# Reordered quantisation and first hidden-layer products: input integers, the first gate/up group on the tensor engine, Pool's scale and third input chunk, and the split of the second hidden chunk

A Trainium2 kernel in raw Bass, reviewed for correctness before it was run.

## The reference

~~~python
import numpy as np
import jax
import jax.numpy as jnp
def _softmax(x, axis=-1):
    return jax.nn.softmax(x, axis=axis)
def _gelu(x):
    return jax.nn.gelu(x, approximate=True)
def _silu(x):
    return jax.nn.silu(x)
def _sigmoid(x):
    return jax.nn.sigmoid(x)
def _layernorm(x, axis=-1, eps=1e-05):
    m = jnp.mean(x, axis=axis, keepdims=True)
    v = jnp.var(x, axis=axis, keepdims=True)
    return (x - m) / jnp.sqrt(v + eps)
def _scatter_add(tgt, idx, src, axis=0):
    return tgt.at[idx].add(src)
def _segment_sum(src, seg, n):
    return jax.ops.segment_sum(src, seg, n)
kernel_name = 'mk_flamingo_gated_d1_seqx_r4_978543'
def setup_inputs(seed: int=0):
    np.random.seed(seed)
    _w = jnp.asarray
    def _rec_inputs():
        import jax
        import jax.numpy as jnp
        _rk = jax.random.key(seed)
        x = 7.22e-05 + 1 * jax.random.normal(jax.random.fold_in(_rk, 1), (8, 256, 256), jnp.float32)
        _lenS = 256 - jax.random.randint(jax.random.fold_in(_rk, 7), (8,), 0, max(1, 256 // 4) + 1, jnp.int32)
        _lenS2 = 256 - jax.random.randint(jax.random.fold_in(_rk, 8), (8,), 0, max(1, 256 // 4) + 1, jnp.int32)
        _ctx_1024P = jax.random.normal(jax.random.fold_in(_rk, 11), (8, 16, 256), jnp.float32)
        _ctx_1024c = jax.random.dirichlet(jax.random.fold_in(_rk, 511), 0.3 * jnp.ones((16,), jnp.float32), (8, 256))
        _ctx_1024t = jnp.einsum('bsk,bkd->bsd', _ctx_1024c, _ctx_1024P)
        _ctx_1024t = _ctx_1024t * jax.lax.rsqrt(jnp.mean(jnp.square(_ctx_1024t)) + 1e-12) * 0.953939
        ctx_1024 = 4.13588e-05 + 0.999923 * (_ctx_1024t + 0.3 * jax.random.normal(jax.random.fold_in(_rk, 611), (8, 256, 256), jnp.float32))
        _g = jax.random.normal(jax.random.fold_in(_rk, 9001), (2, 1), jnp.float32)
        _g = jnp.sign(_g) * jnp.maximum(jnp.abs(_g), 1.0) + (_g == 0) * 1.0
        g_xattn = _g[0]
        g_ffn = _g[1]
        return (x, ctx_1024, g_xattn, g_ffn)
    x, ctx_1024, g_xattn, g_ffn = _rec_inputs()
    def _L0_xattn_setup():
        import jax, jax.numpy as jnp
        import numpy as np
        SEQD, EMBD, HEAD = (512, 256, 256)
        BATCH = 4
        key = jax.random.key(seed)
        ks = jax.random.split(key, 6)
        q = jax.random.normal(ks[0], (BATCH, SEQD, EMBD), dtype=jnp.float32)
        k = jax.random.normal(ks[1], (BATCH, SEQD, EMBD), dtype=jnp.float32)
        v = jax.random.normal(ks[2], (BATCH, SEQD, EMBD), dtype=jnp.float32)
        s = 1.0 / np.sqrt(EMBD)
        Wq = jax.random.uniform(ks[3], (HEAD, EMBD), jnp.float32, -s, s)
        Wk = jax.random.uniform(ks[4], (HEAD, EMBD), jnp.float32, -s, s)
        Wv = jax.random.uniform(ks[5], (HEAD, EMBD), jnp.float32, -s, s)
        return {'q': q, 'k': k, 'v': v, 'Wq': Wq, 'Wk': Wk, 'Wv': Wv}
    _L0_xattn_all = _L0_xattn_setup()
    _L0_xattn_in = {k: v for k, v in _L0_xattn_all.items() if k in ('Wq', 'Wk', 'Wv')}
    del _L0_xattn_all
    def _L0_ffn_setup():
        import jax, jax.numpy as jnp
        import numpy as np
        QMAX = 127.0
        def _ste_round(v):
            return v + jax.lax.stop_gradient(jnp.round(v) - v)
        def _act_fake_quant(x, clip_factor):
            scale = jax.nn.sigmoid(clip_factor) * jnp.max(jnp.abs(x)) / QMAX
            return jnp.clip(_ste_round(x / scale), -QMAX - 1.0, QMAX) * scale
        def _weight_fake_quant(w):
            scale = jnp.max(jnp.abs(w), axis=1, keepdims=True) / QMAX
            return jnp.clip(_ste_round(w / scale), -QMAX - 1.0, QMAX) * scale
        key = jax.random.key(seed)
        k1, k2, k3, k4 = jax.random.split(key, 4)
        B, S, H, I = (8, 2048, 256, 704)
        return {'x': jax.random.normal(k1, (B, S, H), dtype=jnp.float32), 'clip_x': jnp.full((1,), 4.0, dtype=jnp.float32), 'clip_down': jnp.full((1,), 4.0, dtype=jnp.float32), 'w_gate': jax.random.normal(k2, (I, H), dtype=jnp.float32) * 0.02, 'w_up': jax.random.normal(k3, (I, H), dtype=jnp.float32) * 0.02, 'w_down': jax.random.normal(k4, (H, I), dtype=jnp.float32) * 0.02}
    _L0_ffn_all = _L0_ffn_setup()
    _L0_ffn_in = {k: v for k, v in _L0_ffn_all.items() if k in ('clip_x', 'clip_down', 'w_gate', 'w_up', 'w_down')}
    del _L0_ffn_all
    return {'x': x, 'ctx_1024': ctx_1024, 'g_xattn': g_xattn, 'g_ffn': g_ffn, 'L0_xattn_Wq': _L0_xattn_in['Wq'], 'L0_xattn_Wk': _L0_xattn_in['Wk'], 'L0_xattn_Wv': _L0_xattn_in['Wv'], 'L0_ffn_clip_x': _L0_ffn_in['clip_x'], 'L0_ffn_clip_down': _L0_ffn_in['clip_down'], 'L0_ffn_w_gate': _L0_ffn_in['w_gate'], 'L0_ffn_w_up': _L0_ffn_in['w_up'], 'L0_ffn_w_down': _L0_ffn_in['w_down']}
def reference(x, ctx_1024, g_xattn, g_ffn, L0_xattn_Wq, L0_xattn_Wk, L0_xattn_Wv, L0_ffn_clip_x, L0_ffn_clip_down, L0_ffn_w_gate, L0_ffn_w_up, L0_ffn_w_down):
    import jax
    import jax.numpy as jnp
    def _L0_xattn_ref(q, k, v, Wq, Wk, Wv):
        import jax, jax.numpy as jnp
        import numpy as np
        SEQD, EMBD, HEAD = (512, 256, 256)
        BATCH = 4
        seqd = q.shape[1]
        qh = jnp.einsum('bse,he->bsh', q, Wq)
        kh = jnp.einsum('bse,he->bsh', k, Wk)
        vh = jnp.einsum('bse,he->bsh', v, Wv)
        scores = jnp.einsum('bqh,bkh->bqk', qh, kh) / jnp.sqrt(jnp.float32(HEAD))
        causal = jnp.tril(jnp.ones((seqd, seqd), dtype=bool))
        scores = jnp.where(causal, scores, -jnp.inf)
        probs = jax.nn.softmax(scores, axis=1)
        return jnp.einsum('bqk,bkh->bqh', probs, vh)
    def _L0_ffn_ref(x, clip_x, clip_down, w_gate, w_up, w_down):
        import jax, jax.numpy as jnp
        import numpy as np
        QMAX = 127.0
        def _ste_round(v):
            return v + jax.lax.stop_gradient(jnp.round(v) - v)
        def _act_fake_quant(x, clip_factor):
            scale = jax.nn.sigmoid(clip_factor) * jnp.max(jnp.abs(x)) / QMAX
            return jnp.clip(_ste_round(x / scale), -QMAX - 1.0, QMAX) * scale
        def _weight_fake_quant(w):
            scale = jnp.max(jnp.abs(w), axis=1, keepdims=True) / QMAX
            return jnp.clip(_ste_round(w / scale), -QMAX - 1.0, QMAX) * scale
        xq = _act_fake_quant(x, clip_x[0])
        gate = jnp.einsum('bsh,ih->bsi', xq, _weight_fake_quant(w_gate))
        up = jnp.einsum('bsh,ih->bsi', xq, _weight_fake_quant(w_up))
        h = _act_fake_quant(jax.nn.silu(gate) * up, clip_down[0])
        return jnp.einsum('bsi,hi->bsh', h, _weight_fake_quant(w_down))
    x = x + jnp.tanh(g_xattn[0]) * _L0_xattn_ref(_layernorm(x, axis=-1), ctx_1024, ctx_1024, L0_xattn_Wq, L0_xattn_Wk, L0_xattn_Wv)
    x = x + jnp.tanh(g_ffn[0]) * _L0_ffn_ref(_layernorm(x, axis=-1), L0_ffn_clip_x, L0_ffn_clip_down, L0_ffn_w_gate, L0_ffn_w_up, L0_ffn_w_down)
    return x
_drawn_inputs = setup_inputs
def setup_inputs(seed=0):
    import zlib
    import numpy as np
    out = dict(_drawn_inputs(seed))
    spreads = {}
    factors = {}
    for name, (base, spread) in spreads.items():
        noise = np.random.default_rng([zlib.crc32(name.encode()), seed]).standard_normal(out[name].shape)
        drawn = base * np.exp(spread * noise) if base else spread * noise
        out[name] = jnp.asarray(drawn.astype(out[name].dtype))
    for name, factor in factors.items():
        out[name] = (out[name] * factor).astype(out[name].dtype)
    return out
~~~

## The kernel before

This version passed the check below.

Parts that the change does not touch are left out, as marked.

~~~python
from contextlib import ExitStack
import concourse.bass as bass
from concourse import mybir
P = 128
F32 = mybir.dt.float32
BF16 = mybir.dt.bfloat16
I16 = mybir.dt.int16
ALU = mybir.AluOpType
ACT = mybir.ActivationFunctionType
AX = mybir.AxisListType
B, S, D, I = 8, 256, 256, 704
KT = D // P
QT = S // P
NT = B * QT
HALF = B * S // 2
CH = 512
FULL = I // P
REST = I - FULL * P
SLOTS = FULL + 1
WD_BLOCKS = FULL + 2
STEPS = NT // 2
LAST = B - 1
HQ_BUFS = 3
WIDE_FROM = 4
QMAX = 127.0
LN_EPS = 1e-5
MASKED = -1e30
SCORE_SCALE = float(D) ** -0.5
WARM_AT_START = 10
WARM_BEFORE_MAX = 2
WARM_AT_BARRIER2 = 7
FIRST_SLOTS = 6
SECOND_ACT_SLOTS = 7
THIRD_ACT_SLOTS = 7
def gated_block(nc, x, xc_in, wq_in, wk_in, wvT_in, scalars_in, wgu_in, wd_in, spread, out):
    assert S == 256 and D == 256 and REST == P // 2 and B == 8 and HALF == 2 * CH
    with ExitStack() as stack:
        def sb(name, shape, dt=F32):
            return stack.enter_context(nc.sbuf_tensor(name, shape, dt))
        def sem(name):
            return stack.enter_context(nc.semaphore(name))
        xs = sb("xs", [P, NT, D])
        shared = sb("shared", [P, (2 * FULL + 1) * HALF])
        XC = B * 2 * KT * S
        xc = shared[:, 0:XC].rearrange("p (b n t s) -> p b n t s", b=B, n=2, t=KT)
        wgu = shared[:, XC:XC + SLOTS * 2 * D].rearrange("p (s n d) -> p s n d", s=SLOTS, n=2)
        hid = shared[:].rearrange("p (s n) -> p s n", n=HALF)
        wq_sb = sb("wq_sb", [P, KT, D])
        wk_sb = sb("wk_sb", [P, KT, D])
        wvT = sb("wvT", [P, KT, D])
        wvT_g = sb("wvT_g", [P, KT, D])
        wd = sb("wd", [P, KT, WD_BLOCKS * P])
        scalars = sb("scalars", [P, 4])
        tanh_g = sb("tanh_g", [P, 2])
        exp_clip = sb("exp_clip", [P, 2])
        one_exp = sb("one_exp", [P, 2])
        sig_clip = sb("sig_clip", [P, 2])
        clip_scale = sb("clip_scale", [P, 2])
        ident = sb("ident", [P, P])
        ident_bf = sb("ident_bf", [P, P], BF16)
        causal = sb("causal", [P, S])
        dense = sb("dense", [P, CH], BF16)
        ones = sb("ones", [P, P])
        minus_half = sb("minus_half", [P, QT])
# ... lines 65 to 86 left out
        xn2 = sb("xn2", [P, NT, D])
        xn2T = sb("xn2T", [P, KT, CH])
        neg_mean = sb("neg_mean", [P, B, QT])
        neg_dev = sb("neg_dev", [P, 2 * QT, D])
# ... lines 91 to 102 left out
        wd_q = sb("wd_q", [P, KT, WD_BLOCKS * P], BF16)
        wguT = sb("wguT", [P, SLOTS, 2, KT, P], BF16)
        wdT = sb("wdT", [P, WD_BLOCKS, D], BF16)
        col_max = sb("col_max", [P, 2])
# ... lines 107 to 121 left out
        ps = stack.enter_context(nc.psum_tensor("ps", [P, 8, CH], F32))
        U, V0, V1, SC, AT, X2, RB, WT = range(8)
        VB = (V0, V1, WT, V0, V1, WT, V0, V1)
        TB = (U, V0, V1, SC, X2, WT, AT, RB)
        TURN_ORDER = (0, 1, 2, 4, 5, 3, 6, 7)
        def bank(n):
            return ps[:, n, :]
        def bank2(n):
# ... lines 130 to 240 left out
        X_GROUPS = ((0, 1), (1, 2), (2, 4), (4, 6), (6, 8))
# ... lines 242 to 245 left out
        def _(sp):
# ... lines 247 to 293 left out
            sp.wait_ge(stored, 16 * (STEPS + 1))
        @block.gpsimd
        def _(pool):
            nc.gpsimd.memset(dense[:], 1.0).then_inc(dense_set, 1)
            nc.gpsimd.memset(ones[:], 1.0).then_inc(ones_set, 1)
            nc.gpsimd.memset(ident[:], 0.0).then_inc(zeroed, 1)
            nc.gpsimd.memset(causal[:], 0.0).then_inc(zeroed, 1)
            nc.gpsimd.memset(minus_half[:], -0.5).then_inc(consts, 1)
            pool.wait_ge(zeroed, 2)
            nc.gpsimd.affine_select(out=ident[:], in_=ident[:], compare_op=ALU.not_equal, fill=1.0, base=0,
                                    pattern=[[-1, P]], channel_multiplier=1).then_inc(consts, 1)
            nc.gpsimd.affine_select(out=causal[:, 0:P], in_=causal[:, 0:P], compare_op=ALU.is_ge, fill=MASKED, base=0,
                                    pattern=[[1, P]], channel_multiplier=-1).then_inc(consts, 1)
            pool.wait_ge(consts, 3)
            nc.gpsimd.tensor_copy(ident_bf[:], ident[:]).then_inc(consts, 1)
            nc.gpsimd.memset(xfactor[:], 1.0).then_inc(factors_set, 1)
            def inverse_deviation1(b):
                pool.wait_ge(mv1_done, b + 1)
                nc.gpsimd.tensor_scalar(var1[:, b], mv1[:, b, :, 1], LN_EPS, 1.0, ALU.add, ALU.mult).then_inc(
                    var1_done, 1)
                pool.wait_ge(var1_done, b + 1)
                nc.gpsimd.tensor_tensor(rstd1[:, b], var1[:, b], minus_half[:], ALU.pow).then_inc(rstd1_done, 1)
            def inverse_deviation2(b):
                pool.wait_ge(mv2_done, b + 1 if b < LAST else B + 1)
                nc.gpsimd.tensor_scalar(var2[:, b], mv2[:, b, :, 1], LN_EPS, 1.0, ALU.add, ALU.mult).then_inc(
                    var2_done, 1)
                pool.wait_ge(var2_done, b + 1)
                if b == LAST - 1:
                    pool.wait_ge(factors_set, 1)
                nc.gpsimd.tensor_tensor(inverse2(b), var2[:, b], minus_half[:], ALU.pow).then_inc(rstd2_done, 1)
            def apply2(b):
                nc.gpsimd.tensor_scalar(neg_mean[:, b], mv2[:, b, :, 0], -1.0, 1.0, ALU.mult, ALU.mult).then_inc(
                    neg_mean_done, 1)
                pool.wait_ge(neg_mean_done, b + 1)
                pool.wait_ge(rstd2_done, b + 1)
                for t in range(QT):
                    last = nc.gpsimd.tensor_scalar(xn2[:, QT * b + t, :], xs[:, QT * b + t, :], neg_mean[:, b, t:t + 1],
                                                   rstd2[:, b, t:t + 1], ALU.add, ALU.mult)
                last.then_inc(xn2_ready, 1)
            for b in range(3):
                inverse_deviation1(b)
            pool.wait_ge(tanh_done, 1)
            pool.wait_ge(wv_here, 16)
            nc.gpsimd.tensor_scalar(wvT_g[:].rearrange("p k d -> p (k d)"), wvT[:].rearrange("p k d -> p (k d)"),
                                    tanh_g[:, 0:1], 1.0, ALU.mult, ALU.mult).then_inc(wv_g_ready, 1)
            for b in range(B):
                if b == LAST - 1:
                    pool.wait_ge(wdint_done, KT)
                    nc.gpsimd.tensor_copy(wd_q[:], wd_i16[:]).then_inc(wd_q_done, 1)
                if 1 <= b < LAST:
                    inverse_deviation2(b - 1)
                    apply2(b - 1)
                if b + 3 < B:
                    inverse_deviation1(b + 3)
            for b in (LAST - 1, LAST):
                inverse_deviation2(b)
            for b in (LAST - 1, LAST):
                pool.wait_ge(rstd2_done, b + 1)
                pool.wait_ge(neg_dev_done, QT * (b - LAST + 2))
                for t in range(QT):
                    last = nc.gpsimd.tensor_scalar(xn2[:, QT * b + t, :], neg_dev[:, QT * (b - LAST + 1) + t, :],
                                                   inverse2(b)[:, t:t + 1], -1.0, ALU.mult, ALU.mult)
                last.then_inc(xn2_ready, 1)
            pool.wait_ge(act_inv_done, 1)
            pool.wait_ge(xn2T_ready, 2)
            nc.gpsimd.tensor_scalar(xq_i16[:, :, 2 * CH:3 * CH], xn2T[:], act_inv[:, 0:1], 1.0, ALU.mult,
                                    ALU.mult).then_inc(xq_int_pool, 1)
            pool.wait_ge(act_scale_done, 1)
            nc.gpsimd.tensor_scalar(gu_scale[:].rearrange("p s n -> p (s n)"), wscale[:].rearrange("p s n -> p (s n)"),
                                    act_scale[:, 0:1], 1.0, ALU.mult, ALU.mult).then_inc(gu_scale_done, 1)
            for i in range(FULL):
                pool.wait_ge(silu_done[1], i + 1)
                pool.wait_ge(up_out_done, i + 1)
                nc.gpsimd.tensor_tensor(hid[:, 2 * i + 1, :], up_sb[i % 2][:], silu1[i % 2][:],
                                        ALU.mult).then_inc(hid_done[1], 1)
            pool.wait_ge(act_scale_done, 2)
            nc.gpsimd.tensor_scalar(out_scale[:], wdscale[:], act_scale[:, 1:2], tanh_g[:, 1:2], ALU.mult,
                                    ALU.mult).then_inc(out_scale_done, 1)
            pool.wait_ge(act_inv_done, 2)
            for c in (2, 3):
                pool.wait_ge(hq_ready, c - 1)
                nc.gpsimd.tensor_scalar(hq_i16[c % HQ_BUFS][:, THIRD_ACT_SLOTS:, :],
                                        hid[:, THIRD_ACT_SLOTS:, c * P:(c + 1) * P], act_inv[:, 1:2], 1.0, ALU.mult,
                                        ALU.mult).then_inc(hq_int_pool, 1)
        @block.tensor
        def _(pe):
            def warm_up(products, bk):
                for _ in range(products):
                    nc.tensor.matmul(bank(bk), dense[:, 0:P], dense[:], start=True, stop=True)
            def keep_warm(products, bk):
                for _ in range(products):
                    nc.tensor.matmul(bank(bk)[:, 0:P], ones[:], ones[:], start=True, stop=True)
            def values_tile(b, k):
                weights = wvT_g if b == LAST else wvT
                for e in range(KT):
                    last = nc.tensor.matmul(bank2(VB[b])[:, k, :], ctxT(b)[:, e, k * P:(k + 1) * P], weights[:, e, :],
                                            start=(e == 0), stop=(e == KT - 1))
                return last
            def values(b):
                if b >= 2:
                    pe.wait_ge(xc_here[b - 2], 16)
                if b >= 3:
                    pe.wait_ge(vh_ready, b - 2)
                for k in range(QT):
                    last = values_tile(b, k)
                last.then_inc(v_done, 1)
            def project_queries(b):
                if b == 1:
                    pe.wait_ge(xT_here[b], 16)
                else:
                    pe.wait_ge(xc_here[b - 2], 16)
                for f in range(KT):
                    for e in range(KT):
                        last = nc.tensor.matmul(query_bank(b, f), a_sb[:, e, f * P:(f + 1) * P], xT(b)[:, e, :],
                                                start=(e == 0), stop=(e == KT - 1))
                    last.then_inc(u_done, 1)
            def spread_deviation(b):
# ... lines 411 to 413 left out
                for t in range(QT):
                    last = nc.tensor.transpose(bank(RB)[:, t * P:(t + 1) * P],
                                               rstd1[:, b, t:t + 1].to_broadcast([P, P]), ident[:])
                last.then_inc(rb_done, 1)
            def scores(b):
                pe.wait_ge(uT_ready, KT * (b + 1))
                for k, (c0, n) in enumerate(((0, S), (S, P))):
                    for f in range(KT):
                        last = nc.tensor.matmul(bank(SC)[:, c0:c0 + n], ctxT(b)[:, f, k * P:(k + 1) * P],
                                                uT[b % 2][:, f, k * P:S], start=(f == 0), stop=(f == KT - 1))
                last.then_inc(scores_done, 1)
            def attend(b):
# ... lines 426 to 428 left out
                if b >= 1:
                    pe.wait_ge(x1_done, b)
                nc.tensor.matmul(bank2(AT)[:, 0, :], probs0[p][:, 0:P], vh[p][:, 0, :], start=True, stop=True)
                nc.tensor.matmul(bank2(AT)[:, 1, :], probs0[p][:, P:S], vh[p][:, 0, :], start=True, stop=False)
                nc.tensor.matmul(bank2(AT)[:, 1, :], probs1[p][:], vh[p][:, 1, :], start=False,
                                 stop=True).then_inc(attn_done, 1)
            def transposes2(b):
                pe.wait_ge(xn2_ready, b + 1)
                for e in range(KT):
                    for t in range(QT):
                        last = nc.tensor.transpose(bank2(TB[b])[:, e, t * P:(t + 1) * P],
                                                   xn2[:, QT * b + t, e * P:(e + 1) * P], ident[:])
                last.then_inc(tr2_done, 1)
# ... lines 442 to 460 left out
            for f in range(KT):
                for e in range(KT):
                    pe.wait_ge(a_ready, e + 1)
                    last = nc.tensor.matmul(query_bank(0, f), a_sb[:, e, f * P:(f + 1) * P], xT(0)[:, e, :],
                                            start=(e == 0), stop=(e == KT - 1))
                last.then_inc(u_done, 1)
# ... lines 467 to 471 left out
            for b in range(LAST - 1):
# ... lines 473 to 477 left out
                if b + 2 < LAST:
                    values(b + 2)
                else:
                    pe.wait_ge(xc_here[LAST - 2], 16)
                    pe.wait_ge(vh_ready, LAST - 2)
# ... lines 483 to 495 left out
            pe.wait_ge(rbc_ready, WIDE_FROM)
            nc.tensor.matmul(bank(RB)[:, 0:D], ident[:], xs[:, NT - 2, :], start=True, stop=False)
            pe.wait_ge(max_done, B + 1)
            nc.tensor.matmul(bank(SC)[:, 0:D], ident[:], xs[:, NT - 1, :], start=True, stop=False)
            pe.wait_ge(exp_done, B)
            pe.wait_ge(vh_ready, B)
            nc.tensor.matmul(bank(RB)[:, 0:D], probs0[p][:, 0:P], vh[p][:, 0, :], start=False, stop=True).then_inc(
                attn_done, 1)
            nc.tensor.matmul(bank(SC)[:, 0:D], probs0[p][:, P:S], vh[p][:, 0, :], start=False, stop=False)
            pe.wait_ge(exp_done, B + 1)
            pe.wait_ge(vh_ready, B + 1)
            nc.tensor.matmul(bank(SC)[:, 0:D], probs1[p][:], vh[p][:, 1, :], start=False, stop=True).then_inc(
                attn_done, 1)
            for b in (0, 1, 2, 4, 5):
                transposes2(b)
            pe.wait_ge(x1_done, LAST)
            keep_warm(WARM_BEFORE_MAX, AT)
            pe.wait_ge(x1_out, 1)
            spread_max(0, RB)
            pe.wait_ge(x1_out, QT)
            transposes2(3)
            transposes2(6)
            pe.wait_ge(act_scale_done, 1)
            transposes2(7)
            pe.wait_ge(wguT_here, 16 * SLOTS)
            def gate_banks_read(half):
                return silu_done[half]
            def up_banks_read(half):
                return hid_done[0] if half == 0 else up_out_done
            def gate_input(half, c, k):
                if half == 0:
                    pe.wait_ge(xq_ready, KT * c + k + 1)
                elif k == 0:
                    pe.wait_ge(xq_ready, 2 * KT + c + 1)
            def hidden(i, half):
                for g, (read, done) in enumerate(((gate_banks_read(half), gate_done[half]),
                                                  (up_banks_read(half), up_done[half]))):
                    if i > 0:
                        pe.wait_ge(read, i)
                    for c in range(2):
                        for k in range(KT):
                            if i == 0 and g == 0:
                                gate_input(half, c, k)
                            col = (2 * half + c) * CH
                            last = nc.tensor.matmul(bank(4 * half + 2 * g + c), wguT[:, i, g, k, :],
                                                    xq[:, k, col:col + CH], start=(k == 0), stop=(k == KT - 1))
                    last.then_inc(done, 1)
            for i in range(FULL):
                for half in range(2):
                    if i == 0 and half == 1:
                        pe.wait_ge(xq_int_act, 3)
                    hidden(i, half)
            pe.wait_ge(silu_done[0], FULL)
            pe.wait_ge(hid_done[0], FULL)
            for c in range(2):
                for g, done in enumerate((gate_done[0], up_done[0])):
                    for half in range(2):
                        rows = slice(half * REST, (half + 1) * REST)
                        for k in range(KT):
                            col = (2 * half + c) * CH
                            last = nc.tensor.matmul(ps[rows, 2 * g + c, :], wguT[:, FULL, g, k, rows],
                                                    xq[:, k, col:col + CH], start=(k == 0), stop=(k == KT - 1))
                    last.then_inc(done, 1)
            def turn_x1(c):
                for t in range(KT):
                    for half in range(2):
                        last = nc.tensor.transpose(bank(X1T_BANKS[c])[:, (2 * t + half) * P:(2 * t + half + 1) * P],
                                                   xs[:, STEPS * half + c, t * P:(t + 1) * P], ident[:])
                last.then_inc(x1_turned, 1)
            pe.wait_ge(silu_done[1], FULL)
            turn_x1(0)
            turn_x1(1)
            pe.wait_ge(up_out_done, FULL)
            turn_x1(2)
            turn_x1(3)
            pe.wait_ge(silu_done[0], FULL + 2)
            turn_x1(4)
            turn_x1(5)
            pe.wait_ge(hid_done[0], FULL + 2)
# ... lines 575 to 579 left out
            def down_products(c, t, slots):
                cols = slice(t * P, (t + 1) * P)
                for i in slots:
                    if i < FULL:
                        nc.tensor.matmul(down_half(c, t), wdT[:, i, cols],
                                         hq[c % HQ_BUFS][:, 2 * i:2 * i + 2, :].rearrange("p h n -> p (h n)"),
                                         start=(i == 0), stop=False)
                    else:
                        for half in range(2):
                            last = nc.tensor.matmul(down_half(c, t)[:, half * P:(half + 1) * P],
                                                    wdT[:, FULL + half, cols], hq[c % HQ_BUFS][:, 2 * FULL, :],
                                                    start=False, stop=(half == 1))
                        last.then_inc(down_done, 1)
            pe.wait_ge(wdT_here, 16 * KT)
            first = FIRST_SLOTS // 2
            for part, slots in enumerate((range(0, first), range(first, SLOTS))):
                pe.wait_ge(hq_ready, part + 1)
                for t in range(KT):
                    down_products(0, t, slots)
            for c in range(1, STEPS):
                pe.wait_ge(hq_ready, c + 2)
                if c < STEPS - 1:
                    pe.wait_ge(x1T_ready, min(c + 4, STEPS))
                else:
                    pe.wait_ge(res_done, 1)
                for t in range(KT):
                    down_products(c, t, range(SLOTS))
        @block.scalar
        def _(act):
# ... lines 609 to 612 left out
            def deviation_out(b):
                act.wait_ge(rb_done, b + 1)
                nc.scalar.copy(r_bc[b % 2][:], bank(RB)[:, 0:S]).then_inc(rbc_ready, 1)
            def exponentials(b):
                p = b % 2
# ... lines 618 to 650 left out
            def x1T_out(c):
                act.wait_ge(x1_turned, c + 1)
                nc.scalar.copy(x1T[:, c].rearrange("p t n -> p (t n)"), bank(X1T_BANKS[c])).then_inc(x1T_ready, 1)
            for e, bk in enumerate((X2, AT)):
                act.wait_ge(a_mm, e + 1)
                nc.scalar.activation(a_sb[:, e, :], bank(bk)[:, 0:D], ACT.Copy, scale=SCORE_SCALE).then_inc(a_ready, 1)
            deviation_out(0)
            deviation_out(1)
# ... lines 659 to 689 left out
            for t, bk in enumerate((RB, SC)):
                nc.scalar.copy(xs[:, NT - QT + t, :], bank(bk)[:, 0:D]).then_inc(x1_out, 1)
            for n, b in enumerate((4, 5)):
                act.wait_ge(tr2_done, turned(b))
                nc.scalar.copy(xn2T[:, :, n * S:(n + 1) * S], bank2(TB[b])).then_inc(xn2T_ready, 1)
            act.wait_ge(act_inv_done, 1)
            for b in (1, 3, 6, 7):
                act.wait_ge(tr2_done, turned(b))
                nc.scalar.activation(xq_i16[:, :, b * S:(b + 1) * S], bank2(TB[b]), ACT.Copy,
                                     scale=act_inv[:, 0:1]).then_inc(xq_int_act, 1)
            def silu_unit(i, half, p):
                act.wait_ge(gate_done[half], i + 1)
                if half == 0 and i > 0:
                    act.wait_ge(hid_done[0], i)
# ... lines 704 to 708 left out
            def up_out(i, p):
                act.wait_ge(up_done[1], i + 1)
                nc.scalar.activation(up_sb[p][:], ps[:, 6:8, :].rearrange("p c n -> p (c n)"), ACT.Copy,
                                     scale=gu_scale[:, i, 1:2]).then_inc(up_out_done, 1)
# ... lines 713 to 719 left out
            for c in range(2):
                act.wait_ge(gate_done[0], FULL + c + 1)
                nc.scalar.activation(silu0[:, c * CH:(c + 1) * CH], bank(c), ACT.Silu,
                                     scale=gu_scale[:, FULL, 0:1]).then_inc(silu_done[0], 1)
            for c in range(STEPS):
                x1T_out(c)
            act.wait_ge(act_inv_done, 2)
            def hidden_ints(c, s0, s1):
                nc.scalar.activation(hq_i16[c % HQ_BUFS][:, s0:s1, :], hid[:, s0:s1, c * P:(c + 1) * P], ACT.Copy,
                                     scale=act_inv[:, 1:2]).then_inc(hq_int_act, 1)
            hidden_ints(0, 0, 3)
            hidden_ints(0, FIRST_SLOTS, FIRST_SLOTS + 3)
            hidden_ints(1, 0, SECOND_ACT_SLOTS)
            hidden_ints(2, 0, THIRD_ACT_SLOTS)
            for c in range(HQ_BUFS, STEPS):
                act.wait_ge(hq_ready, c - 1)
                hidden_ints(c, 0, THIRD_ACT_SLOTS if c == HQ_BUFS else 2 * FULL + 1)
        @block.vector
        def _(dve):
# ... lines 739 to 748 left out
            def scale_queries(b, f):
                dve.wait_ge(u_done, KT * b + f + 1)
                dve.wait_ge(rbc_ready, b + 1)
                nc.vector.tensor_tensor(uT[b % 2][:, f, :], query_bank(b, f), r_bc[b % 2][:],
                                        ALU.mult).then_inc(uT_ready, 1)
            def scale_queries_whole(b):
                dve.wait_ge(u_done, KT * (b + 1))
                if b < WIDE_FROM:
                    dve.wait_ge(rbc_ready, b + 1)
                    nc.vector.tensor_tensor(uT[b % 2][:], bank2(U), r_bc[b % 2][:].unsqueeze(1).to_broadcast([P, KT, S]),
                                            ALU.mult).then_inc(uT_ready, KT)
                else:
                    dve.wait_ge(r_wide_here[b - WIDE_FROM], 16)
                    r_rows = r_wide[:, b - WIDE_FROM].rearrange("q p t -> q t p")
                    nc.vector.tensor_tensor(uT[b % 2][:].rearrange("q f (t p) -> q f t p", t=QT),
                                            bank2(U).rearrange("q f (t p) -> q f t p", t=QT),
                                            r_rows.unsqueeze(1).to_broadcast([P, KT, QT, P]),
                                            ALU.mult).then_inc(uT_ready, KT)
            def row_max(b):
                dve.wait_ge(scores_done, b + 1)
# ... lines 769 to 802 left out
            def weight_scale(n):
                dve.wait_ge(wmax_done, n + 1)
                nc.vector.tensor_scalar(wscale[:, 2 * n:2 * n + 2], wmax[:, 2 * n:2 * n + 2], 1.0 / QMAX, None,
                                        ALU.mult).then_inc(wscale_done, 1)
                dve.wait_ge(wscale_done, n + 1)
                nc.vector.reciprocal(winv[:, 2 * n:2 * n + 2], wscale[:, 2 * n:2 * n + 2]).then_inc(winv_done, 1)
# ... lines 809 to 821 left out
            def down_weight_scale():
                dve.wait_ge(wdmax_done, KT)
                nc.vector.tensor_scalar(wdscale[:], wdmax[:], 1.0 / QMAX, None, ALU.mult).then_inc(wdscale_done, KT)
                dve.wait_ge(wdscale_done, KT)
                nc.vector.reciprocal(wdinv[:], wdscale[:]).then_inc(wdinv_done, 1)
            def clip_scales():
# ... lines 828 to 831 left out
                dve.wait_ge(clip_step, 2)
                nc.vector.tensor_scalar(clip_scale[:], sig_clip[:], 1.0 / QMAX, None, ALU.mult).then_inc(clip_step, 1)
                dve.wait_ge(clip_step, 3)
                dve.wait_ge(consts, 2)
                for n in range(2):
                    nc.vector.tensor_scalar(clip_diag[:, n, :], ident[:], clip_scale[:, n:n + 1], None,
                                            ALU.mult).then_inc(clip_diag_done, 1)
            for b in range(2):
                stats1(b)
# ... lines 841 to 887 left out
            largest2(LAST - 2)
            for t, bk in enumerate((RB, SC)):
                dve.wait_ge(attn_done, B + t)
                nc.vector.bn_stats(bn2[:, LAST, t, :], bank(bk)[:, 0:D]).then_inc(bn2_done, 1)
                dve.wait_ge(bn2_done, B + t)
                nc.vector.bn_aggr(mv2[:, LAST, t, :], bn2[:, LAST, t, :]).then_inc(mv2_done, 1)
            for n in range(2 * QT):
                dve.wait_ge(neg_dev_done, n + 1)
                nc.vector.tensor_reduce(xmax[:, B - 2 + n:B - 1 + n], neg_dev[:, n, :], AX.X, ALU.max,
                                        apply_absolute_value=True).then_inc(xmax_done, 1)
            dve.wait_ge(xmax_done, B - 2 + 2 * QT)
            dve.wait_ge(rstd2_done, B)
            nc.vector.tensor_tensor_reduce(xmax_all[:], xmax[:], xfactor[:], 1.0, 0.0, ALU.mult, ALU.max,
                                           accum_out=col_max[:, 0:1]).then_inc(col_max_done, 1)
            def global_scale(n, bk):
                dve.wait_ge(max_spread, n + 1)
                nc.vector.tensor_reduce(act_scale[:, n:n + 1], bank(bk)[:, 0:P], AX.X, ALU.max).then_inc(
                    act_scale_done, 1)
                dve.wait_ge(act_scale_done, n + 1)
                nc.vector.reciprocal(act_inv[:, n:n + 1], act_scale[:, n:n + 1]).then_inc(act_inv_done, 1)
            global_scale(0, RB)
            def input_ints(b):
                dve.wait_ge(tr2_done, turned(b))
                nc.vector.tensor_scalar(xq_i16[:, :, b * S:(b + 1) * S], bank2(TB[b]), act_inv[:, 0:1], None,
                                        ALU.mult).then_inc(xq_int_dve, 1)
            def input_clip(k, c):
                cols = (slice(None), k, slice(c * CH, (c + 1) * CH))
                nc.vector.tensor_scalar(xq[cols], xq_i16[cols], QMAX, -QMAX - 1, ALU.min, ALU.max).then_inc(
                    xq_ready, 1)
            dve.wait_ge(act_inv_done, 1)
            for b in (0, 2):
                input_ints(b)
            for c in range(2):
                dve.wait_ge(xq_int_dve, c + 1)
                dve.wait_ge(xq_int_act, c + 1)
                for k in range(KT):
                    input_clip(k, c)
            dve.wait_ge(xq_int_pool, 1)
            input_clip(slice(0, KT), 2)
            dve.wait_ge(xq_int_act, 4)
            input_clip(slice(0, KT), 3)
            def product(i):
                dve.wait_ge(up_done[0], i + 1)
                dve.wait_ge(silu_done[0], i + 1)
                nc.vector.scalar_tensor_tensor(
                    out=hid[:, 2 * i, :], in0=ps[:, 2:4, :].rearrange("p c n -> p (c n)"),
                    scalar=gu_scale[:, i, 1:2], in1=silu0[:], op0=ALU.mult, op1=ALU.mult).then_inc(hid_done[0], 1)
            def largest_hidden(n, first, count):
                nc.vector.tensor_reduce(hmax[:, n:n + 1],
                                        hid[:, first:first + count, :].rearrange("p s n -> p (s n)"), AX.X, ALU.max,
                                        apply_absolute_value=True).then_inc(hmax_done, 1)
            dve.wait_ge(gu_scale_done, 1)
            product(0)
            dve.wait_ge(hid_done[0], 1)
            largest_hidden(0, 0, 1)
            for i in range(1, FULL):
                product(i)
                dve.wait_ge(hid_done[1], i)
                dve.wait_ge(hid_done[0], i + 1)
                largest_hidden(i, 2 * i - 1, 2)
            for c in range(2):
                cols = slice(c * CH, (c + 1) * CH)
                dve.wait_ge(up_done[0], FULL + c + 1)
                dve.wait_ge(silu_done[0], FULL + c + 1)
                nc.vector.scalar_tensor_tensor(out=hid[:, 2 * FULL, cols], in0=bank(2 + c),
                                               scalar=gu_scale[:, FULL, 1:2], in1=silu0[:, cols], op0=ALU.mult,
                                               op1=ALU.mult).then_inc(hid_done[0], 1)
            dve.wait_ge(hid_done[1], FULL)
            dve.wait_ge(hid_done[0], FULL + 2)
            largest_hidden(FULL, 2 * FULL - 1, 2)
            dve.wait_ge(hmax_done, FULL + 1)
            nc.vector.tensor_reduce(col_max[:, 1:2], hmax[:], AX.X, ALU.max).then_inc(col_max_done, 1)
            global_scale(1, 7)
            dve.wait_ge(act_inv_done, 2)
            def hidden_ints(c, s0, s1):
                nc.vector.tensor_scalar(hq_i16[c % HQ_BUFS][:, s0:s1, :], hid[:, s0:s1, c * P:(c + 1) * P],
                                        act_inv[:, 1:2], None, ALU.mult).then_inc(hq_int_dve, 1)
            def hidden_clip(c, s0, s1):
                nc.vector.tensor_scalar(hq[c % HQ_BUFS][:, s0:s1, :], hq_i16[c % HQ_BUFS][:, s0:s1, :], QMAX, -QMAX - 1,
                                        ALU.min, ALU.max).then_inc(hq_ready, 1)
            def finish(c, t):
                return nc.vector.scalar_tensor_tensor(out=x1T[:, c, t, :], in0=down_half(c, t),
                                                      scalar=out_scale[:, t:t + 1], in1=x1T[:, c, t, :], op0=ALU.mult,
                                                      op1=ALU.add)
            def finish_step(c):
                dve.wait_ge(down_done, KT * (c + 1))
                dve.wait_ge(x1T_ready, c + 1)
                for t in range(KT):
                    last = finish(c, t)
                last.then_inc(res_done, 1)
            hidden_ints(0, 3, FIRST_SLOTS)
            hidden_ints(0, FIRST_SLOTS + 3, 2 * FULL + 1)
            dve.wait_ge(hq_int_dve, 1)
            dve.wait_ge(hq_int_act, 1)
            hidden_clip(0, 0, FIRST_SLOTS)
            hidden_ints(1, SECOND_ACT_SLOTS, 2 * FULL + 1)
            dve.wait_ge(hq_int_dve, 2)
            dve.wait_ge(hq_int_act, 2)
            hidden_clip(0, FIRST_SLOTS, 2 * FULL + 1)
            dve.wait_ge(hq_int_dve, 3)
            dve.wait_ge(hq_int_act, 3)
            hidden_clip(1, 0, 2 * FULL + 1)
            dve.wait_ge(out_scale_done, 1)
            for c in range(2, STEPS):
                dve.wait_ge(hq_int_act, c + 2)
                if c <= HQ_BUFS:
                    dve.wait_ge(hq_int_pool, c - 1)
                if c >= HQ_BUFS:
                    dve.wait_ge(down_done, KT * (c - HQ_BUFS + 1))
                hidden_clip(c, 0, 2 * FULL + 1)
                finish_step(c - 2)
            finish_step(STEPS - 2)
            dve.wait_ge(x1T_ready, STEPS)
            for t in range(KT):
                dve.wait_ge(down_done, KT * (STEPS - 1) + t + 1)
                finish(STEPS - 1, t).then_inc(res_done, 1)
def kernel(**inputs):
    import numpy as np
    import concourse.bacc as bacc
    from concourse.bass_utils import run_bass_kernel_spmd
    given = {name: np.ascontiguousarray(value) for name, value in inputs.items()}
    def turned(a):
        return a.transpose(0, 2, 1).reshape(B, KT, P, S).transpose(0, 2, 1, 3)
    def by_rows(a):
        return a.reshape(KT, P, D).transpose(1, 0, 2)
    def slots(a):
        rest = a[FULL * P:I]
# ... lines 1015 to 1031 left out
    args = [nc.dram_tensor(name, a.shape, mybir.dt.from_np(a.dtype), kind="ExternalInput").ap()
            for name, a in arrays.items()]
    spread = nc.dram_tensor("spread", (B - WIDE_FROM, P, QT), F32).ap()
    out = nc.dram_tensor("out_0", (P, STEPS, 2, D), F32, kind="ExternalOutput").ap()
# ... lines 1036 to 1041 left out
~~~

## The change

The change aims to start the first gate and up products sooner after the global activation scale is known. The vector engine clips the first 512-column chunk before it converts the second. The tensor engine does gate and up for chunk 0 before it needs chunk 1. Pool computes the small `gu_scale` first and delays its large conversion until the first clips are out, and the hidden-layer integer work is interleaved and re-split in the same spirit.

~~~diff
--- before.py
+++ after.py
@@ -29,9 +29,9 @@
 WARM_AT_START = 10
 WARM_BEFORE_MAX = 2
 WARM_AT_BARRIER2 = 7
 FIRST_SLOTS = 6
-SECOND_ACT_SLOTS = 7
+SECOND_ACT_SLOTS = 6
 THIRD_ACT_SLOTS = 7
 def gated_block(nc, x, xc_in, wq_in, wk_in, wvT_in, scalars_in, wgu_in, wd_in, spread, out):
     assert S == 256 and D == 256 and REST == P // 2 and B == 8 and HALF == 2 * CH
     with ExitStack() as stack:
@@ -353,15 +353,16 @@
                 for t in range(QT):
                     last = nc.gpsimd.tensor_scalar(xn2[:, QT * b + t, :], neg_dev[:, QT * (b - LAST + 1) + t, :],
                                                    inverse2(b)[:, t:t + 1], -1.0, ALU.mult, ALU.mult)
                 last.then_inc(xn2_ready, 1)
-            pool.wait_ge(act_inv_done, 1)
-            pool.wait_ge(xn2T_ready, 2)
-            nc.gpsimd.tensor_scalar(xq_i16[:, :, 2 * CH:3 * CH], xn2T[:], act_inv[:, 0:1], 1.0, ALU.mult,
-                                    ALU.mult).then_inc(xq_int_pool, 1)
             pool.wait_ge(act_scale_done, 1)
             nc.gpsimd.tensor_scalar(gu_scale[:].rearrange("p s n -> p (s n)"), wscale[:].rearrange("p s n -> p (s n)"),
                                     act_scale[:, 0:1], 1.0, ALU.mult, ALU.mult).then_inc(gu_scale_done, 1)
+            pool.wait_ge(act_inv_done, 1)
+            pool.wait_ge(xn2T_ready, 2)
+            pool.wait_ge(xq_ready, KT)
+            nc.gpsimd.tensor_scalar(xq_i16[:, :, 2 * CH:3 * CH], xn2T[:], act_inv[:, 0:1], 1.0, ALU.mult,
+                                    ALU.mult).then_inc(xq_int_pool, 1)
             for i in range(FULL):
                 pool.wait_ge(silu_done[1], i + 1)
                 pool.wait_ge(up_out_done, i + 1)
                 nc.gpsimd.tensor_tensor(hid[:, 2 * i + 1, :], up_sb[i % 2][:], silu1[i % 2][:],
@@ -370,9 +371,9 @@
             nc.gpsimd.tensor_scalar(out_scale[:], wdscale[:], act_scale[:, 1:2], tanh_g[:, 1:2], ALU.mult,
                                     ALU.mult).then_inc(out_scale_done, 1)
             pool.wait_ge(act_inv_done, 2)
             for c in (2, 3):
-                pool.wait_ge(hq_ready, c - 1)
+                pool.wait_ge(hq_ready, 2)
                 nc.gpsimd.tensor_scalar(hq_i16[c % HQ_BUFS][:, THIRD_ACT_SLOTS:, :],
                                         hid[:, THIRD_ACT_SLOTS:, c * P:(c + 1) * P], act_inv[:, 1:2], 1.0, ALU.mult,
                                         ALU.mult).then_inc(hq_int_pool, 1)
         @block.tensor
@@ -521,31 +522,39 @@
             def gate_banks_read(half):
                 return silu_done[half]
             def up_banks_read(half):
                 return hid_done[0] if half == 0 else up_out_done
-            def gate_input(half, c, k):
-                if half == 0:
-                    pe.wait_ge(xq_ready, KT * c + k + 1)
-                elif k == 0:
-                    pe.wait_ge(xq_ready, 2 * KT + c + 1)
+            def first_hidden():
+                for c in range(2):
+                    for g, done in enumerate((gate_done[0], up_done[0])):
+                        for k in range(KT):
+                            if g == 0:
+                                pe.wait_ge(xq_ready, KT * c + k + 1)
+                            last = nc.tensor.matmul(bank(2 * g + c), wguT[:, 0, g, k, :],
+                                                    xq[:, k, c * CH:(c + 1) * CH], start=(k == 0), stop=(k == KT - 1))
+                        if c == 1:
+                            last.then_inc(done, 1)
             def hidden(i, half):
                 for g, (read, done) in enumerate(((gate_banks_read(half), gate_done[half]),
                                                   (up_banks_read(half), up_done[half]))):
                     if i > 0:
                         pe.wait_ge(read, i)
                     for c in range(2):
                         for k in range(KT):
-                            if i == 0 and g == 0:
-                                gate_input(half, c, k)
+                            if i == 0 and g == 0 and k == 0:
+                                pe.wait_ge(xq_ready, 2 * KT + c + 1)
                             col = (2 * half + c) * CH
                             last = nc.tensor.matmul(bank(4 * half + 2 * g + c), wguT[:, i, g, k, :],
                                                     xq[:, k, col:col + CH], start=(k == 0), stop=(k == KT - 1))
                     last.then_inc(done, 1)
             for i in range(FULL):
                 for half in range(2):
-                    if i == 0 and half == 1:
-                        pe.wait_ge(xq_int_act, 3)
-                    hidden(i, half)
+                    if i == 0 and half == 0:
+                        first_hidden()
+                    else:
+                        if i == 0:
+                            pe.wait_ge(xq_int_act, 3)
+                        hidden(i, half)
             pe.wait_ge(silu_done[0], FULL)
             pe.wait_ge(hid_done[0], FULL)
             for c in range(2):
                 for g, done in enumerate((gate_done[0], up_done[0])):
@@ -914,11 +923,10 @@
                 cols = (slice(None), k, slice(c * CH, (c + 1) * CH))
                 nc.vector.tensor_scalar(xq[cols], xq_i16[cols], QMAX, -QMAX - 1, ALU.min, ALU.max).then_inc(
                     xq_ready, 1)
             dve.wait_ge(act_inv_done, 1)
-            for b in (0, 2):
-                input_ints(b)
             for c in range(2):
+                input_ints(2 * c)
                 dve.wait_ge(xq_int_dve, c + 1)
                 dve.wait_ge(xq_int_act, c + 1)
                 for k in range(KT):
                     input_clip(k, c)
@@ -975,16 +983,16 @@
                 for t in range(KT):
                     last = finish(c, t)
                 last.then_inc(res_done, 1)
             hidden_ints(0, 3, FIRST_SLOTS)
-            hidden_ints(0, FIRST_SLOTS + 3, 2 * FULL + 1)
             dve.wait_ge(hq_int_dve, 1)
             dve.wait_ge(hq_int_act, 1)
             hidden_clip(0, 0, FIRST_SLOTS)
-            hidden_ints(1, SECOND_ACT_SLOTS, 2 * FULL + 1)
+            hidden_ints(0, FIRST_SLOTS + 3, 2 * FULL + 1)
             dve.wait_ge(hq_int_dve, 2)
             dve.wait_ge(hq_int_act, 2)
             hidden_clip(0, FIRST_SLOTS, 2 * FULL + 1)
+            hidden_ints(1, SECOND_ACT_SLOTS, 2 * FULL + 1)
             dve.wait_ge(hq_int_dve, 3)
             dve.wait_ge(hq_int_act, 3)
             hidden_clip(1, 0, 2 * FULL + 1)
             dve.wait_ge(out_scale_done, 1)
~~~

## The check

The check is the build for the chip, then a run in the instruction-level simulator with its race detector on. The run must end, and the outputs must be finite and agree with the reference within bounds. The ways it can end:

A. it passes
B. a data race: two accesses to the same memory (SBUF, PSUM or DRAM) that nothing orders, a PSUM bank conflict among them
C. a semaphore race: a wait that different increments can meet, or an increment or clear that is not ordered with a wait and can change what the wait sees
D. deadlock or hang: instructions wait on each other for ever, whether the build finds the cycle, the simulator stops, or the run times out
E. NaN or inf turns up in an output or on the way
F. wrong values: finite, but they differ from the reference by more than the check allows
G. a read of memory that was never written or still holds another tile's data, or an access out of bounds
H. the build refuses the kernel: no space, an operand or instruction that the hardware rules do not allow, or a check of the builder such as low-precision accumulation
I. the chip stops the program with an error

## The review, before the run

**PSUM banks in `first_hidden` (highest risk).** From `U, V0, V1, SC, AT, X2, RB, WT = range(8)` and `TB = (U, V0, V1, SC, X2, WT, AT, RB)`, the transposed inputs of batches 0, 1, 2, 3 lie in banks 0, 1, 2, 3. The vector engine reads banks 0 and 2 with `input_ints`. ScalarE reads banks 1 and 3. The new products write `bank(2 * g + c)`.

| Order | Product | Bank | `xq_ready` reached |
|---|---|---|---|
| 1 | c=0 gate | 0 | 2 |
| 2 | c=0 up | 2 | 2, no further wait |
| 3 | c=1 gate | 1 | 4 |
| 4 | c=1 up | 3 | 4 |

Banks 0, 1 and 3 are covered:
- Bank 0: `xq_ready` 1 implies `xq_int_dve >= 1`.
- Bank 1: the first clip also waited for `xq_int_act >= 1`.
- Bank 3: `xq_ready` 4 follows `xq_int_act >= 2`.

Bank 2 is not covered. The vector loop is now `input_ints(2 * c)`, the two waits, then two `input_clip`s. Its order is therefore `input_ints(0)`, clip(0,0), clip(1,0), `input_ints(2)`, clip(0,1), clip(1,1).

The second clip raises `xq_ready` to 2. That releases the tensor engine through two gate matmuls and then into the up matmul on bank 2. `input_ints(2)`, which reads `bank2(TB[2])` = bank 2, is issued only after that clip.

The up branch waits for nothing, because `pe.wait_ge(xq_ready, KT * c + k + 1)` stands under `if g == 0`. No semaphore from `input_ints(2)` reaches the tensor engine before `xq_ready >= 3`, which is one product group too late. The earlier waits on `act_scale_done` and `wguT_here` do not cover this read either.

The old code was safe for two reasons. Both `input_ints` preceded any clip, and both gate groups, with waits up to 4, preceded any write to banks 2 and 3.

The overlap is also likely in time. The vector read covers 512 fp32 columns from PSUM, roughly 0.66 µs by the VectorE table. The up matmul starts after two 512-column matmuls, about 0.43 µs warm. The Trainium skill, "PSUM — Partial Sum Buffer", says a tensor-engine write and a vector read of one bank and quadrant at once are a collision with wrong data. Even without exact overlap, the write can replace batch 2's transposed input before it is quantised.

**Other places**
- `gate_done[0]` and `up_done[0]` still rise once for i = 0, under `if c == 1`. Each comes after both chunks, so the readers of `ps[:, 2:4, :]` see complete sums.
- `hidden(0, 1)`: bank 4 waits for `xq_int_act` 3 (batch 6). Banks 5 and 7 were copied earlier by ScalarE. Bank 6 is written after `xq_ready` 6, which implies `xq_int_act` 4. Safe.
- Pool's new `pool.wait_ge(xq_ready, KT)` needs only the first two clips, which do not depend on anything that Pool issues after this wait. The third clip group waits for `xq_int_pool`, so there is no cycle.
- `gu_scale` first: it needs `act_scale_done` 1 and weight scales from earlier vector work, as before. It shares no data with the conversion that follows.
- The `hq_ready` wait is now 2 for both c = 2 and c = 3. c = 3 reuses `hq_i16[0]`, whose two clips give exactly 2. For c = 2 the wait is only stricter.
- Split of hidden chunk 1: ScalarE writes slots 0..5 and the vector engine 6..10, all 11 slots once. `hq_int_dve` goes 1, 2, 3 in the order in which it is waited for, and `hq_int_act` 1, 2, 3 still matches.
- Shapes, dtypes, SBUF space and the arithmetic are unchanged. Each semaphore in the change has one incrementing engine.

The least trustworthy place is the c = 0, g = 1 matmul into bank 2 against `input_ints(2)`. The race detector should report it before any value comparison.

Chances: A 4%, B 89%, C 1%, D 1%, E 0%, F 4%, G 1%, H 0%, I 0%.

Forecast: B.

## The result

The version failed with a data race.

~~~text
PsumBankConflict: PSUM bank conflict (core 0): PE WRITE(ps) and the earlier DVE READ(ps) both use PSUM bank 2, partitions 0-31, and nothing orders them: the earlier instruction is DVE instruction #163 and engine PE is only synchronized with DVE instructions through #162. Two engines may not access one 2048-byte PSUM bank within the same 32-partition quadrant at the same time, reads included and whether or not their bytes overlap (here partitions 0-127 on DVE and 0-127 on PE): the bank is one single-ported RAM per partition and the hardware does not arbitrate. On trn2 the NEFF runs to completion and NRT reports TRAINIUM_NC_ERROR_TYPE_PSUM_COLLISION (NRT_EXEC_COMPLETED_WITH_ERR, code 1004), a colliding read can return corrupted data and a colliding Activation or DVE write is mostly dropped; measured for every pairing of a PE write, an Activation read or write and a DVE read or write in one block, clean across quadrants and across banks. Order the two with a semaphore wait, or put them on different banks. (neuron-cc's scheduler fences such pairs, in a pass concourse does not run; Tile serializes the accesses to each PSUM bank.)
Prior Instruction I-1318 : DVE TensorScalarPtr wait:S[tr2_done]>=3 out=[dt.int16@xq_i16_set+512:[[4096, 128], [2048, 2], [1, 256]]] in=[dt.float32@ps_set+1024:[[4096, 128], [1, 512]], dt.float32@act_inv_set:[[2, 128], [1, 1]]] op0=AluOpType.mult reverse0=False op1=AluOpType.bypass reverse1=False apply_transpose=False is_tensor_scalar_addr=False is_scalar_tensor_tensor=False is_tensor_tensor_scan=False negate_second_output=False  update:S[xq_int_dve]++1
Current Instruction I-548 :  PE Matmult out=[dt.float32@ps_set+1024:[[4096, 128], [1, 512]]] in=[dt.bfloat16@xq_set:[[4096, 128], [1, 512]], dt.bfloat16@wguT_set+256:[[3072, 128], [1, 128]]] start_tensor_calc=True stop_tensor_calc=False tile_size=(128, 128) tile_position=(0, 0) 
~~~

## The repair

A later version passed the same check. Against the failing version:

~~~diff
--- before.py
+++ after.py
@@ -116,19 +116,19 @@
         up_sb = [sb(f"up_sb{p}", [P, HALF]) for p in range(2)]
         hmax = sb("hmax", [P, FULL + 1])
         out_scale = sb("out_scale", [P, KT])
         hq_i16 = [ints[:, p * (2 * FULL + 1) * P:(p + 1) * (2 * FULL + 1) * P].rearrange("p (s n) -> p s n", n=P)
                   for p in range(HQ_BUFS)]
         hq = [sb(f"hq{p}", [P, 2 * FULL + 1, P], BF16) for p in range(HQ_BUFS)]
         ps = stack.enter_context(nc.psum_tensor("ps", [P, 8, CH], F32))
         U, V0, V1, SC, AT, X2, RB, WT = range(8)
         VB = (V0, V1, WT, V0, V1, WT, V0, V1)
-        TB = (U, V0, V1, SC, X2, WT, AT, RB)
+        TB = (U, V1, V0, SC, X2, WT, AT, RB)
         TURN_ORDER = (0, 1, 2, 4, 5, 3, 6, 7)
         def bank(n):
             return ps[:, n, :]
         def bank2(n):
             return ps[:, n, :].rearrange("p (t d) -> p t d", t=2)
         def inverse2(b):
             return rstd2[:, b] if b < LAST - 1 else xfactor[:, B - 2 + QT * (b - B + 2):B - 2 + QT * (b - B + 3)]
         def xn2_rows(b):
             return xn2[:, QT * b:QT * (b + 1), :]
~~~

## Why

The fault is in two places that are each harmless alone.

**The vector engine.** The loop now issues `input_ints(2 * c)` inside `for c in range(2)`. The order is `input_ints(0)`, two clips, `input_ints(2)`, two clips. The first two clips, which raise `xq_ready` to 2, stand before `input_ints(2)` in the vector engine's program.

**The tensor engine.** In `first_hidden`, c = 0 does the gate group into bank 0 and then the up group into `bank(2 * g + c)` = bank 2. The only wait, `pe.wait_ge(xq_ready, KT * c + k + 1)`, stands under `if g == 0`. With `KT` = 2 the c = 0 trip has waited for at most 2 when it writes bank 2.

**The bank.** `TB = (U, V0, V1, SC, X2, WT, AT, RB)` puts batch 2's transposed input in `V1`, which is bank 2. `input_ints(2)` reads it there. Nothing the tensor engine has waited for comes after that read.

**The tool message.**
- The vector instruction reads `ps_set+1024`. That is 2 × 512, the start of bank 2.
- It writes `xq_i16_set+512` = 2 × 256, which is batch 2, and updates `xq_int_dve`. This is `input_ints(2)`.
- The matmul writes `ps_set+1024`, reads `xq_set` at offset 0, and takes weights at `wguT_set+256`, one `KT` × `P` step into slot 0. This is c = 0, g = 1, k = 0, with start true and stop false.
- The tensor engine is synchronised through vector instruction #162, and the read is #163. That agrees with #162 being the second clip, the one that raises `xq_ready` to 2.

The version before passed because both `input_ints` preceded every clip. Its gate groups for both chunks, with waits up to 4, also preceded any write to banks 2 and 3.

**The repair.** It is one line: `TB = (U, V1, V0, SC, X2, WT, AT, RB)`. Batch 1 now lies in bank 2 and batch 2 in bank 1.
- c = 0 up writes bank 2, now read by ScalarE for batch 1. The first clip follows `dve.wait_ge(xq_int_act, c + 1)` with value 1, and ScalarE's loop `for b in (1, 3, 6, 7)` makes batch 1 that first increment. So `xq_ready` 1 already covers the read.
- c = 1 gate writes bank 1, now read by `input_ints(2)`. That matmul waits for `xq_ready` 3, raised by a clip that follows `dve.wait_ge(xq_int_dve, c + 1)` with value 2. So the read is complete.
- Banks 0 and 3 keep their batches and their order.

All readers and writers of these inputs in the printed code go through `TB`, so the values do not move. The transposes into the swapped banks come after `pe.wait_ge(vh_ready, B + 1)`, when the value products in `V0` and `V1` have been read.

This is a cure: the semaphore edges that already existed now cover each bank's reader, and no wait was added or removed. All other lines of the change stayed as they were and passed with it, so the check finds no second fault in them.

An extra wait for `xq_int_dve` 2 before the c = 0 up group would also order the pair, at the cost of some of the early start (not run). The evidence does not show how far the two accesses would overlap in time, nor what values the failing version would have produced.

## On a chip

Yes, it could do harm. The code puts no wait between the two, and the Trainium skill, "PSUM — Partial Sum Buffer", says a tensor-engine write and a vector read of one bank and quadrant at once raise a collision and that the read mostly returns wrong data. If the matmul instead lands before the read, batch 2's transposed input is overwritten, as the code shows; nothing shown measures whether either occurs in this kernel on a chip.

## The review in hindsight

The review was right on the letter, the bank, the two instructions and the missing wait. The deciding step was to write out the bank of each of the four product groups beside the `xq_ready` value reached, and then to place `input_ints(2)` after the second clip in the new vector order. It also explained why the old order had been safe, which is what the change gave up.

One weak point is the paragraph on overlap in time. It compares about 0.66 µs with about 0.43 µs, assumes a warm tensor-engine clock and leaves out the delay of the semaphore, so it gives only a plausible picture. The verdict did not need it, since the message objects to the missing order and not to a measured overlap.

## What to carry to other kernels

When work is reordered to start a consumer earlier, list for each PSUM bank the last access by each other engine and the first new writer, and name the semaphore value that orders each pair. A wait that guards an operand in SBUF covers the output bank only if every earlier reader of that bank is sure to have finished before that increment. Where the counts fall one group short, assigning the banks so that an existing edge covers each read can cure it without a new wait, as the repair here did.
